# A change to a kernel

A Trainium2 kernel in raw Bass. Each change is traced through the code before it is run; then its result is given, and at the end why.

## The inputs

The reference program's inputs, by name, type and shape:

~~~text
x: float32 [2500, 256]
src: int32 [40000]
dst: int32 [40000]
edge_attr_64: float32 [40000, 64]
edge_type_8: int32 [40000]
edge_weight: float32 [40000]
L0_gnn_basis: float32 [4, 256, 256]
L0_gnn_comp: float32 [8, 4]
L0_gnn_loop_weight: float32 [256, 256]
L0_gnn_bias_param: float32 [256]
L0_ffn_router_w1: float32 [256, 128]
L0_ffn_router_b1: float32 [128]
L0_ffn_router_w2: float32 [128, 6]
L0_ffn_router_b2: float32 [6]
L0_ffn_expert_w1: float32 [6, 256, 256]
L0_ffn_expert_b1: float32 [6, 256]
L0_ffn_expert_w2: float32 [6, 256, 256]
L0_ffn_expert_b2: float32 [6, 256]
L0_ffn_expert_w3: float32 [6, 256, 256]
L0_ffn_expert_b3: float32 [6, 256]
L1_gnn_Wq: float32 [256, 256]
L1_gnn_bq: float32 [256]
L1_gnn_Wk: float32 [256, 256]
L1_gnn_bk: float32 [256]
L1_gnn_Wv: float32 [256, 256]
L1_gnn_bv: float32 [256]
L1_gnn_We: float32 [64, 32]
L1_gnn_be: float32 [32]
L1_gnn_Wo: float32 [256, 256]
L1_gnn_bo: float32 [256]
L1_gnn_ln1_g: float32 [256]
L1_gnn_ln1_b: float32 [256]
L1_gnn_ln2_g: float32 [256]
L1_gnn_ln2_b: float32 [256]
L1_gnn_W1: float32 [256, 1024]
L1_gnn_b1: float32 [1024]
L1_gnn_W2: float32 [1024, 256]
L1_gnn_b2: float32 [256]
L1_gnn_alpha: float32 [1]
L1_gnn_beta: float32 [1]
L1_ffn_router_w: float32 [8, 256]
L1_ffn_w1: float32 [8, 256, 256]
L1_ffn_b1: float32 [8, 256]
L1_ffn_w2: float32 [8, 256, 256]
L1_ffn_b2: float32 [8, 256]
~~~

## The kernel

This version passes the check below. Parts that the changes do not touch are left out, as marked.

~~~python
from contextlib import ExitStack
import concourse.bass as bass
from concourse import mybir
P = 128
N = 2500
NT = -(-N // P)
NP = NT * P
BT = 4
BLK = BT * P
NB = NP // BLK
D = 256
DK = D // P
E = 40000
G = 8
ET = -(-E // (P * G)) * G
EP = ET * P
W = 32
XS = NP // W
KS = ET + XS
ACCW = NP + W
# ... lines 21 to 23 left out
E0 = 6
E1 = 8
H = 8
DH = D // H
ED = 64
FF = 4 * D
FK = FF // P
# ... lines 31 to 36 stand in the diff
ALU = mybir.AluOpType
ACT = mybir.ActivationFunctionType
AX = mybir.AxisListType
COLS = {"rb1": 1, "eb1": 2 * E0, "eb2": 2 * E0, "ln1_g": 2, "ln1_b": 2, "ln2_g": 2, "ln2_b": 2,
        "bo": 2, "gb1": FK, "mb1": 2 * E1}
ROWS = {"bias0": D, "rb2": E0, "qkvb": 3 * D, "b2": D, "alpha": 1, "beta": 1, "comp": NREL * NBASE}
# ... lines 43 to 48 left out
COL, NCOL = places(COLS)
ROW, NROW = places(ROWS)
class Tally:
    def __init__(self, sem, i=0, per=0, base=0):
        self.sem, self.i, self.per, self.n, self.base = sem, i, per, 0, base
    def at(self, n):
        return self.i * self.per + (self.base + n)
    def mark(self, ins):
        ins.then_inc(self.sem, 1)
        self.n += 1
    def wait(self, eng):
        eng.wait_ge(self.sem, self.at(self.n))
    def close(self):
        assert self.n == self.per, (self.n, self.per)
def settle(eng):
    eng.nop(nofuse=True)
def ds(a, n):
# ... lines 66 to 87 stand in the diff
        lastS = m.sb("lastS", [P, ET])
        spanF = m.sb("spanF", [P, ET])
        spanI = m.sb("spanI", [P, ET], I32)
        moreI = m.sb("moreI", [P, ET], I32)
        more = m.sb("more", [P, ET])
        upto = m.sb("upto", [P, ET])
        past = m.sb("past", [P, ET])
        sel = m.sb("sel", [P, ET])
        pidx = m.sb("pidx", [P, 1])
        tidx = m.sb("tidx", [P, ET])
        xt = m.sb("xt", [P, 8])
        winx = m.sb("winx", [P, XS])
# ... lines 100 to 109 stand in the diff
        extra_turned = m.sem("extra_turned")
# ... lines 111 to 138 stand in the diff
                nc.gpsimd.iota(tidx[:, :], [[1, ET]], base=0, channel_multiplier=0, **kw)
                nc.gpsimd.iota(g.rev[:, :], [[-1, E1]], base=E1, channel_multiplier=0, **kw)
                nc.gpsimd.iota(g.tile[:, 0:ET], [[1, ET]], base=0, channel_multiplier=0)
                nc.gpsimd.memset(g.srcI[:, ET:KS + G], 0).then_inc(shapes_ready, 1)
# ... lines 143 to 161 stand in the diff
                    t.wait(dve)
                    for b in range(NBASE):
                        c = ROW["comp"][0] + r * NBASE + b
                        ins = nc.vector.scalar_tensor_tensor(out=g.coef[:, 0:ET, b], in0=hit[:, :], scalar=g.rows[:, c:c + 1],
                                                             in1=g.coef[:, 0:ET, b], op0=ALU.mult, op1=ALU.add)
# ... lines 167 to 209 left out
                nc.vector.tensor_copy(pickl[:, :], xt[:, 7:8].to_broadcast([P, P])).then_inc(extra_ready, 1)
# ... lines 211 to 216 left out
                over = dve.value_load(g.over[0:1, 0:1], min_val=0, max_val=2 * NP)
                with dve.If(over):
                    with dve.Fori(0, XS) as k:
                        tl = dve.value_load(g.tile[0:1, ds(k + ET, 1)], min_val=0, max_val=ET - 1)
                        nc.vector.tensor_tensor(g.dstrel[:, ds(k + ET, 1)], dstF[:, ds(tl, 1)], winx[:, ds(k, 1)], ALU.subtract)
                        nc.vector.tensor_copy(g.coef[:, ds(k + ET, 1), :], g.coef[:, ds(tl, 1), :])
                        nc.vector.tensor_copy(g.srcI[:, ds(k + ET, 1)], g.srcI[:, ds(tl, 1)]).then_inc(moved, 1)
                    dve.wait_ge(moved, XS)
            @block.tensor
            def _(pe):
                pe.wait_ge(picks_ready, 1)
                pe.wait_ge(dst_ready, 1)
                nc.tensor.matmul(psF[:, 0:ET], pick0[:, :], dstF[:, :], start=True, stop=True)
                nc.tensor.matmul(psL[:, 0:ET], pickl[:, :], dstF[:, :], start=True, stop=True).then_inc(ends_ready, 1)
                pe.wait_ge(extra_ready, 1)
                nc.tensor.matmul(psX[:, 0:P], pick0[:, :], g.ident[:, :], start=True, stop=True)
                nc.tensor.matmul(psX[:, P:2 * P], pickl[:, :], g.ident[:, :], start=True, stop=True).then_inc(extra_turned, 1)
# ... lines 234 to 241 left out
def norm_dve(nc, dve, g, nm, t, i, per, k, src, dst, done=None):
# ... lines 243 to 245 left out
        ins = nc.vector.bn_stats(nm.stat[:, q, :], src(q))
# ... lines 247 to 250 left out
        ins = nc.vector.bn_aggr(nm.mv[:, q, :], nm.stat[:, q, :])
# ... lines 252 to 256 left out
        ins = nc.vector.tensor_scalar(dst(q), src(q), nm.mv[:, q, 0:1], nm.rstd[:, q:q + 1], ALU.subtract, ALU.mult)
# ... lines 258 to 269 left out
def stage_self_loop(nc, d, g):
    with ExitStack() as ctx:
# ... lines 272 to 277 left out
        ch = m.sem("chain")
        xn_ready = m.sem("xn_ready")
        turned = m.sem("turned")
        xnT_ready = m.sem("xnT_ready")
        y_ready = m.sem("y_ready")
        stored = m.sem("stored")
# ... lines 284 to 300 left out
            def _(act):
                with act.Fori(0, NB) as i:
                    norm_act(nc, act, g, nm, i, 1, 0)
                    act.wait_ge(turned, i + 1)
                    nc.scalar.copy(xnT[:, :, :], psT[:, :, :]).then_inc(xnT_ready, 1)
            @block.tensor
            def _(pe):
                with pe.Fori(0, NB) as i:
                    pe.wait_ge(xn_ready, i + 1)
                    turn(nc, g, psT, lambda q: xn[:, q, :]).then_inc(turned, 1)
                    pe.wait_ge(xnT_ready, i + 1)
                    for q in range(BT):
                        for k in range(DK):
                            ins = nc.tensor.matmul(psY[:, q, :], xnT[:, k, q * P:(q + 1) * P], g.loopw[:, k, :],
                                                   start=(k == 0), stop=(k == DK - 1))
                    ins.then_inc(y_ready, 1)
            @block.sync
            def _(sp):
                with sp.Fori(0, NB) as i:
                    sp.wait_ge(xn_ready, i + 1)
                    sp.dma_start(d.xn[ds(i * BLK, BLK), :].rearrange("(t p) c -> p t c", p=P), xn[:, :, :]).then_inc(stored, 16)
                sp.wait_ge(stored, 16 * NB)
# ... lines 323 to 339 left out
def edge_loops(nc, eng, g, body):
    with eng.Fori(0, ET // G) as i:
        body(i)
    over = eng.value_load(g.over[0:1, 0:1], min_val=0, max_val=2 * NP)
# ... lines 344 to 346 left out
def stage_gather0(nc, d, g):
    with ExitStack() as ctx:
# ... lines 349 to 351 left out
        oh = m.sb("oh", [P, 2, 4, W])
# ... lines 353 to 360 left out
        cleared = m.sem("cleared")
        with nc.Block() as block:
            @block.scalar
            def _(act):
                first_indices(nc, g, ixs, copied)
                edge_loops(nc, act, g, lambda i: index_copies(nc, act, g, ixs, got, copied, i))
            @block.gpsimd
            def _(pool):
                edge_loops(nc, pool, g, lambda i: gathers(nc, pool, g, xg, ixs, d.xn, got, copied, z_ready, 1, i))
            @block.vector
            def _(dve):
# ... lines 372 to 385 left out
                def body(i):
                    for b in range(G):
                        w = dve.value_load(g.win[0:1, ds(i * G + b, 1)], min_val=0, max_val=NP)
                        dve.wait_ge(z_ready, i * G + (G + b + 1))
                        dve.wait_ge(z_added, i * G + (b + 4))
                        z = g.ZT[:, :, :, ds(w, W)]
                        nc.vector.tensor_tensor(z, psZ[:, b % 4, 0:DK * NBASE * W].rearrange("p (k b w) -> p k b w", k=DK, b=NBASE),
                                                z, ALU.add).then_inc(z_added, 1)
                        if b % 4 == 3:
                            build(i + 1, b // 4)
# ... lines 396 to 399 left out
            def _(pe):
                free_at_first(nc, g, psZ[0:32, 0, 0:32], z_ready, G)
                def body(i):
# ... lines 403 to 414 left out
def stage_bases(nc, d, g):
    with ExitStack() as ctx:
# ... lines 417 to 422 left out
        turned = m.sem("turned")
# ... lines 424 to 444 left out
            def _(act):
                with act.Fori(0, NB) as i:
                    for o in range(DK):
                        act.wait_ge(sums_ready, i * 2 + (o + 1))
                        act.wait_ge(turned, i + 1)
                        nc.scalar.copy(aT[:, o, :], psA[:, o, :]).then_inc(aT_ready, 1)
            @block.vector
            def _(dve):
                nc.vector.memset(g.spare[0:1, 2:3], 0.0).then_inc(added, 1)
                with dve.Fori(0, NB) as i:
                    dve.wait_ge(turned, i + 2)
                    xb = g.x[:, ds(i * BT, BT), :]
                    nc.vector.tensor_tensor(xb, psB[:, :, :], xb, ALU.add).then_inc(added, 1)
def gates_dve(nc, dve, g, r, t, i, n, psL, bias, last):
# ... lines 459 to 461 left out
    def spread(v):
# ... lines 463 to 490 left out
def mix_dve(nc, dve, r, t, n, g1, g2, done):
    def spread(v):
# ... lines 493 to 511 left out
def stage_experts0(nc, d, g):
# ... lines 513 to 515 left out
    with ExitStack() as ctx:
# ... lines 517 to 531 left out
        psC = m.ps("psC", [P, BT, D])
# ... lines 533 to 539 left out
        with nc.Block() as block:
            @block.vector
            def _(dve):
# ... lines 543 to 546 left out
                with dve.Fori(0, NB) as i:
# ... lines 548 to 577 left out
                    for q in range(BT):
                        dve.wait_ge(s.qkv_made, i * BT + (q + 1))
                        R = (psA if q % 2 == 0 else psB)[:, :, :].rearrange("p a c -> p (a c)")
# ... lines 581 to 587 left out
            def _(act):
                with act.Fori(0, NB) as i:
# ... lines 590 to 594 left out
                    for n, (what, e) in enumerate(order):
                        if what == "C":
                            continue
                        for o in range(DK):
                            src, ready, h, done, b = (psA, s.a_ready, h1, s.h1_ready, "eb1") if what == "A" else \
# ... lines 600 to 624 left out
            def _(pe):
                pe.wait_ge(g.weights0, 16 * 3 * E0)
                pe.wait_ge(g.qkv_loaded, 48)
                with pe.Fori(0, NB) as i:
# ... lines 629 to 635 left out
                    for what, e in order:
# ... lines 637 to 653 left out
                        if what == "C":
                            pe.wait_ge(s.h2_ready, i * (2 * E0) + (2 * e + 2))
                            for q in range(BT):
                                if q % 2 == 0:
                                    pe.wait_ge(s.c_used, i * (E0 * BT) + (e * BT + q + 2))
# ... lines 659 to 668 left out
                        if (what, e) == ("B", 1):
                            pe.wait_ge(s.gate_ready, i + 1)
                            pe.wait_ge(s.c_used, i * (E0 * BT) + BT)
# ... lines 672 to 682 left out
                    turn(nc, g, psW, lambda q: xn[:, q, :]).then_inc(s.turned, 1)
                    pe.wait_ge(s.xT_ready, i * 2 + 2)
                    for q in range(BT):
                        R = psA if q % 2 == 0 else psB
# ... lines 687 to 694 left out
            def _(sp):
                load_later(sp, d, g, s.stored)
                with sp.Fori(0, NB) as i:
                    sp.wait_ge(s.qkv_ready, i * BT + 2 * BT)
                    for j, table in ((1, d.k), (2, d.v)):
                        sp.dma_start(table[ds(i * BLK, BLK), :].rearrange("(t p) c -> p t c", p=P),
                                     qkv[:, :, j * D:(j + 1) * D]).then_inc(s.stored, 16)
                    sp.wait_ge(s.q3_ready, i + 1)
                    sp.dma_start(d.q3[ds(i * (3 * BLK), 3 * BLK), :].rearrange("(t p s) c -> p t s c", p=P, s=3),
                                 q3[:, :, :, :]).then_inc(s.stored, 16)
                sp.wait_ge(s.stored, 48 * NB + 16)
def load_later(sp, d, g, stored):
    for j, w in enumerate((d.wq, d.wk, d.wv)):
        sp.dma_start(g.wqkv[:, :, j * D:(j + 1) * D], w.rearrange("(k p) o -> p k o", p=P)).then_inc(g.qkv_loaded, 16)
    sp.dma_start(d.q3[3 * NP:3 * ACCW, :], g.none[0:3 * W, :]).then_inc(stored, 16)
    for dst, src in ((g.f1[:, :, :], d.f1.rearrange("(k p) o -> p k o", p=P)), (g.f2[:, :, :], d.f2.rearrange("(k p) o -> p k o", p=P)),
# ... lines 711 to 713 left out
        sp.dma_start(dst, src).then_inc(g.loaded1, 16)
N_LOADED1 = 8
def stage_scores(nc, d, g):
    with ExitStack() as ctx:
# ... lines 718 to 721 left out
        eft = m.sb("eft", [ED + 1, 2, 4 * P])
# ... lines 723 to 731 left out
        eft_got = [m.sem(f"eft_got{h}") for h in range(2)]
# ... lines 733 to 735 left out
        (s.copied, s.oh3_ready, s.turned, s.ohT_ready, s.ep_made, s.ep_ready, s.q_ready, s.with_ep, s.product,
         s.s_ready, s.ones) = (m.sem(n) for n in names)
        with nc.Block() as block:
            @block.scalar
            def _(act):
                first_indices(nc, g, ixs, s.copied)
                nc.scalar.copy(g.spare[0:1, 12:13], g.eps[0:1, 0:1]).then_inc(s.ohT_ready, 1)
                nc.scalar.copy(g.spare[0:1, 13:14], g.eps[0:1, 0:1]).then_inc(s.ep_ready, 1)
                def body(i):
                    index_copies(nc, act, g, ixs, got, s.copied, i)
                    for h in range(2):
                        act.wait_ge(s.turned, i * 2 + (h + 3))
                        act.wait_ge(s.q_ready, i * 2 + (h + 1))
                        nc.scalar.copy(ohT[:, h, :], psT[h][0:3 * W, 0:4 * P]).then_inc(s.ohT_ready, 1)
                        act.wait_ge(s.ep_made, i * 2 + (h + 3))
                        act.wait_ge(s.with_ep, i * 2 + (h + 1))
                        nc.scalar.copy(epb[:, h, :, :].rearrange("p t c -> p (t c)"), psE[:, 0:4 * DH]).then_inc(s.ep_ready, 1)
                edge_loops(nc, act, g, body)
            @block.gpsimd
            def _(pool):
# ... lines 756 to 781 stand in the diff
                nc.vector.memset(g.spare[0:1, 1:2], 0.0).then_inc(s.with_ep, 2)
                nc.vector.memset(g.spare[0:1, 2:3], 0.0).then_inc(s.product, 2)
                nc.vector.memset(g.spare[0:1, 3:4], 0.0).then_inc(s.s_ready, 1)
                def build(i, h):
                    dve.wait_ge(s.turned, i * 2 + (h + 1))
                    nc.vector.tensor_tensor(oh3[:, h, :, :], g.iota3[:, :].unsqueeze(1).to_broadcast([P, 4, 3 * W]),
                                            g.dstrel[:, ds(i * G + 4 * h, 4)].unsqueeze(2).to_broadcast([P, 4, 3 * W]),
                                            ALU.is_equal).then_inc(s.oh3_ready, 1)
                def body(i):
                    for h in range(2):
# ... lines 792 to 795 left out
                        nc.vector.tensor_tensor(prod[:, h, :, :].rearrange("p t (a c) -> p t a c", c=DH),
                                                kg[:, 4 * h:4 * h + 4, :].rearrange("p t (a c) -> p t a c", c=DH),
                                                epb[:, h, :, :].unsqueeze(2).to_broadcast([P, 4, H, DH]), ALU.add).then_inc(s.with_ep, 1)
                        dve.wait_ge(s.with_ep, i * 2 + (h + 3))
                        dve.wait_ge(s.q_ready, i * 2 + (h + 3))
                        nc.vector.tensor_tensor(prod[:, h, :, :], prod[:, h, :, :], psQ[:, 4 * h:4 * h + 4, :], ALU.mult).then_inc(s.product, 1)
                        dve.wait_ge(s.product, i * 2 + (h + 3))
                        nc.vector.tensor_reduce(g.S[:, ds(i * G + 4 * h, 4), :].rearrange("p t a -> p (t a)"),
                                                prod[:, h, :, :].rearrange("p t (a c) -> p (t a) c", c=DH), AX.X, ALU.add).then_inc(s.s_ready, 1)
# ... lines 805 to 810 left out
                over = dve.value_load(g.over[0:1, 0:1], min_val=0, max_val=2 * NP)
                with dve.If(over):
                    with dve.Fori(ET // G, KS // G) as i:
                        body(i)
                    dve.wait_ge(s.s_ready, 2 * KS // G + 1)
                    with dve.Fori(0, XS) as k:
                        tl = dve.value_load(g.tile[0:1, ds(k + ET, 1)], min_val=0, max_val=ET - 1)
                        Sd = g.S[:, ds(tl, 1), :]
                        nc.vector.tensor_tensor(Sd, Sd, g.S[:, ds(k + ET, 1), :], ALU.add).then_inc(s.s_ready, 1)
                        dve.wait_ge(s.s_ready, k + (2 * KS // G + 2))
# ... lines 821 to 824 left out
            def _(pe):
                pe.wait_ge(s.ones, 1)
# ... lines 827 to 830 left out
                def body(i):
                    for h in range(2):
# ... lines 833 to 836 left out
                        ins.then_inc(s.turned, 1)
                        pe.wait_ge(eft_got[h], i * 64 + 64)
# ... lines 839 to 851 left out
def stage_maximum(nc, d, g):
    NG = -(-ET // P)
    GT = [min(P, ET - P * j) for j in range(NG)]
    L = NG * H * P
    with ExitStack() as ctx:
        m = Mem(nc, ctx, "max")
        R = m.sb("R", [P, NG, H, P])
        M1 = m.sb("M1", [P, NG, H, P])
        flags = m.sb("flags", [P, L + 1])
# ... lines 861 to 863 left out
        same = m.sb("same", [H, ET])
# ... lines 865 to 869 left out
        ps = m.ps("ps", [P, 6, 512])
        psS = m.ps("psS", [P, 512])
        psR = m.ps("psR", [P, 512])
        ch, tn, pk, bk = m.sem("chain"), m.sem("turned"), m.sem("picked"), m.sem("back")
# ... lines 874 to 876 left out
        with nc.Block() as block:
            @block.tensor
            def _(pe):
# ... lines 880 to 889 left out
                for way in range(2):
                    pe.wait_ge(bk, 2 + 2 * way)
                    X, c = (M1, P - 1) if way == 0 else (M1, 0)
# ... lines 893 to 905 left out
            def _(dve):
                t = Tally(ch)
                T = [0]
                def turned(n=1):
# ... lines 910 to 934 left out
                for way in range(2):
# ... lines 936 to 962 left out
                    src = R[:, :, :, c]
# ... lines 964 to 976 left out
            def _(act):
                act.wait_ge(bk, 7)
                nc.scalar.activation(g.S[:, 0:ET, :], g.S[:, 0:ET, :], ACT.Exp)
def stage_gather1(nc, d, g):
    with ExitStack() as ctx:
# ... lines 982 to 984 left out
        oh = m.sb("oh", [P, 2, 4, W])
# ... lines 986 to 990 left out
        (s.copied, s.oh_ready, s.pv_ready, s.o_ready, s.o_added, s.cleared, s.moved) = (m.sem(n) for n in names)
        with nc.Block() as block:
            @block.scalar
            def _(act):
                first_indices(nc, g, ixs, s.copied)
                edge_loops(nc, act, g, lambda i: index_copies(nc, act, g, ixs, got, s.copied, i))
            @block.gpsimd
            def _(pool):
                edge_loops(nc, pool, g, lambda i: gathers(nc, pool, g, vg, ixs, d.v, got, s.copied, s.pv_ready, 4, i))
            @block.vector
            def _(dve):
# ... lines 1002 to 1005 left out
                over = dve.value_load(g.over[0:1, 0:1], min_val=0, max_val=2 * NP)
                with dve.If(over):
                    with dve.Fori(0, XS) as k:
                        tl = dve.value_load(g.tile[0:1, ds(k + ET, 1)], min_val=0, max_val=ET - 1)
# ... lines 1010 to 1016 left out
                def body(i):
# ... lines 1018 to 1039 left out
            def _(pe):
                free_at_first(nc, g, psO[0:32, 3, 0:32], s.o_ready, 2)
                def body(i):
                    for h in range(2):
                        pe.wait_ge(s.oh_ready, i * 2 + (h + 1))
                        pe.wait_ge(s.pv_ready, i * 2 + (h + 3))
                        pe.wait_ge(s.o_added, i * G + (4 * h + 1))
                        for j in range(4):
                            for c in range(3):
                                ins = nc.tensor.matmul(psO[0:VG, h, (j * 3 + c) * W:(j * 3 + c + 1) * W], pv[:, h, j, c * VG:(c + 1) * VG],
                                                       oh[:, h, j, :], start=True, stop=True)
                        ins.then_inc(s.o_ready, 1)
# ... lines 1052 to 1074 left out
            def _(pool):
                nc.gpsimd.memset(head[:, :, :], 1.0).then_inc(s.head_ready, 1)
                pool.wait_ge(s.head_ready, 1)
                first = DH * (D - 2 * VG)
                nc.gpsimd.affine_select(out=head[:, :, :], in_=head[:, :, :], compare_op=ALU.is_ge, fill=0.0, base=first,
                                        pattern=[[VG, 3], [1, VG]], channel_multiplier=-DH).then_inc(s.head_ready, 1)
                pool.wait_ge(s.head_ready, 2)
                nc.gpsimd.affine_select(out=head[:, :, :], in_=head[:, :, :], compare_op=ALU.is_ge, fill=0.0, base=DH - 1 - first,
                                        pattern=[[-VG, 3], [-1, VG]], channel_multiplier=DH).then_inc(s.head_ready, 1)
            @block.sync
            def _(sp):
                for w_sb, w in ((g.mw1, d.mw1), (g.mw2, d.mw2)):
                    for e in range(E1):
                        sp.dma_start(w_sb[:, e, :, :], w[e].rearrange("(k p) o -> p k o", p=P)).then_inc(g.weights1, 16)
# ... lines 1089 to 1171 left out
def stage_experts1(nc, d, g):
# ... lines 1173 to 1175 left out
    with ExitStack() as ctx:
# ... lines 1177 to 1182 left out
        spare = m.sb("spare", [1, DH])
# ... lines 1184 to 1186 left out
        psC = m.ps("psC", [P, BT, D])
# ... lines 1188 to 1192 left out
        with nc.Block() as block:
            @block.vector
            def _(dve):
# ... lines 1196 to 1198 left out
                with dve.Fori(0, NB) as i:
# ... lines 1200 to 1216 left out
                    dve.wait_ge(s.stored, i * 16 + 16)
                    nc.vector.tensor_tensor(acc[:, :, :], psW[:, :, :].rearrange("p a c -> p (a c)").rearrange("p (t c) -> p t c", t=BT),
                                            xn[:, :, :], ALU.add).then_inc(s.acc_ready, 1)
                    dve.wait_ge(s.acc_ready, i + 2)
                    for e in range(E1):
                        for q in range(BT):
# ... lines 1223 to 1225 left out
                            nc.vector.scalar_tensor_tensor(out=acc[:, q, :], in0=psC[:, q, :], scalar=r.gate[:, q, e:e + 1],
                                                           in1=acc[:, q, :], op0=ALU.mult, op1=ALU.add).then_inc(s.c_used, 1)
                    dve.wait_ge(s.c_used, i * (E1 * BT) + (E1 * BT + BT))
                    nc.vector.tensor_tensor(acc[:, :, :], acc[:, :, :], g.x[:, ds(i * BT, BT), :], ALU.add).then_inc(s.out_ready, 1)
                    t.close()
            @block.scalar
            def _(act):
                with act.Fori(0, NB) as i:
                    norm_act(nc, act, g, nm, i, 1, 0)
                    act.wait_ge(s.turned, i + 1)
# ... lines 1236 to 1238 left out
                    for e in range(E1):
# ... lines 1240 to 1243 left out
                        if e == 1:
                            act.wait_ge(s.gate_turned, i + 1)
                            nc.scalar.copy(r.gateT[:, :], psC[0:E1, 0:2, :].rearrange("p a c -> p (a c)")).then_inc(s.gateT_ready, 1)
            @block.tensor
            def _(pe):
                pe.wait_ge(g.weights1, 16 * 2 * E1)
                with pe.Fori(0, NB) as i:
                    pe.wait_ge(s.acc_ready, i + 1)
                    pe.wait_ge(s.xn_ready, i + 1)
                    turn(nc, g, psW, lambda q: xn[:, q, :]).then_inc(s.turned, 1)
# ... lines 1254 to 1290 left out
            def _(sp):
                sp.dma_start(spare[:, :], d.be).then_inc(s.stored, 16)
                with sp.Fori(0, NB) as i:
                    sp.wait_ge(s.out_ready, i + 1)
                    sp.dma_start(d.out[ds(i * BLK, BLK), :].rearrange("(t p) c -> p t c", p=P), acc[:, :, :]).then_inc(s.stored, 16)
                sp.wait_ge(s.stored, 16 * NB + 16)
class Names:
# ... lines 1298 to 1304 stand in the diff
    "wo": ([D, D], F32), "f1": ([D, FF], F32), "f2": ([FF, D], F32), "rt": ([D, E1], F32),
    "mw1": ([E1, D, D], F32), "mw2": ([E1, D, D], F32), "mb2": ([E1, D], F32),
# ... lines 1307 to 1318 stand in the diff
        g.identb = m.sb("identb", [P, P], BF16)
        g.iota = m.sb("iota", [P, W])
        g.iota3 = m.sb("iota3", [P, 3 * W])
        g.rev = m.sb("rev", [P, E1])
        g.eps = m.sb("eps", [P, 1])
        g.spare = m.sb("spare", [1, 16])
        g.none = m.sb("none", [P, D], BF16)
        g.cols = m.sb("cols", [P, NCOL])
        g.rows = m.sb("rows", [P, NROW])
        g.x = m.sb("x", [P, NT, D])
        g.srcI = m.sb("srcI", [P, KS + G], I32)
        g.ew = m.sb("ew", [P, ET])
        g.dstF = m.sb("dstF", [P, ET])
        g.dstrel = m.sb("dstrel", [P, KS + G])
# ... lines 1333 to 1338 stand in the diff
        g.b3 = m.sb("b3", [E0, D])
        g.experts = m.sb("experts", [P, 3 * E0, DK, D])
        g.w1, g.w2, g.w3 = (g.experts[:, j * E0:(j + 1) * E0, :, :] for j in range(3))
        g.mw1, g.mw2 = (g.experts[:, j * E1:(j + 1) * E1, :, :] for j in range(2))
        with ExitStack() as sums:
            ms = Mem(nc, sums, "z0")
# ... lines 1345 to 1350 stand in the diff
            if stages >= 2:
                stage_gather0(nc, d, g)
                stage_bases(nc, d, g)
        if stages < 3:
            debug_out(nc, d, g, stages)
# ... lines 1356 to 1388 left out
def debug_out(nc, d, g, stages, what=None, tiles=NT):
    with ExitStack() as ctx:
        s = ctx.enter_context(nc.semaphore("dbg"))
        with nc.Block() as block:
            @block.sync
            def _(sp):
                sp.dma_start(d.out[0:tiles * P, :].rearrange("(t p) c -> p t c", p=P), (g.x if what is None else what)[:, 0:tiles, :]).then_inc(s, 16)
                sp.wait_ge(s, 16)
                sp.wait_ge(g.weights0, 16 * 3 * E0)
                if stages >= 3:
                    sp.wait_ge(g.loaded1, 16 * N_LOADED1)
                if stages == 5:
                    sp.wait_ge(g.weights1, 16 * 2 * E1)
def edge_columns(a, pad):
    import numpy as np
    return np.ascontiguousarray(np.concatenate([a, np.full(EP - E, pad, a.dtype)]).reshape(ET, P).T)
def layout(i):
    import numpy as np
    def cat(names, shape):
        return np.concatenate([np.asarray(i[n]).reshape(shape) for n in names], axis=1)
    x = np.asarray(i["x"])
    out = {
        "x": np.concatenate([x, np.zeros((NP - N, D), x.dtype)]),
        "src": edge_columns(np.asarray(i["src"]), 0), "dst": edge_columns(np.asarray(i["dst"]), N),
# ... lines 1413 to 1419 stand in the diff
    out["cols"] = np.ascontiguousarray(np.concatenate([np.asarray(i[col[n]]).reshape(-1, P) for n in COLS]).T)
    row = {"bias0": ["L0_gnn_bias_param"], "rb2": ["L0_ffn_router_b2"], "qkvb": ["L1_gnn_bq", "L1_gnn_bk", "L1_gnn_bv"],
           "b2": ["L1_gnn_b2"], "alpha": ["L1_gnn_alpha"], "beta": ["L1_gnn_beta"], "comp": ["L0_gnn_comp"]}
    out["rows"] = np.concatenate([cat(row[n], (1, -1)) for n in ROWS], axis=1)
    for name, source in {"basis": "L0_gnn_basis", "loopw": "L0_gnn_loop_weight", "rw1": "L0_ffn_router_w1", "rw2": "L0_ffn_router_w2",
                         "w1": "L0_ffn_expert_w1", "w2": "L0_ffn_expert_w2", "w3": "L0_ffn_expert_w3", "b3": "L0_ffn_expert_b3",
                         "wq": "L1_gnn_Wq", "wk": "L1_gnn_Wk", "wv": "L1_gnn_Wv", "we": "L1_gnn_We", "wo": "L1_gnn_Wo",
                         "f1": "L1_gnn_W1", "f2": "L1_gnn_W2", "mw1": "L1_ffn_w1", "mw2": "L1_ffn_w2", "mb2": "L1_ffn_b2"}.items():
        out[name] = np.asarray(i[source])
    out["be"] = np.asarray(i["L1_gnn_be"]).reshape(1, DH)
# ... lines 1430 to 1438 left out
~~~

## The check

Each version is built for the chip and then run in the instruction-level simulator with its race detector on. The run must end, and the outputs must be finite and agree with the reference within bounds. A version can fail by a data race, a semaphore race, a deadlock, NaN or inf, wrong values, a read of memory that it has not written, or a refusal by the build. The simulator fills memory that was never written with NaN and refuses most reads of bytes that still belong to an earlier tile.

## Change 1, to the kernel above

~~~diff
--- before.py
+++ after.py
@@ -31,6 +31,7 @@
 EPS = 1e-5
 VG = 88
 BIG = 3.0e38
+LINE = EP // P
 F32 = mybir.dt.float32
 BF16 = mybir.dt.bfloat16
 I32 = mybir.dt.int32
@@ -66,22 +67,225 @@
     return bass.ds(a, n)
 class Mem:
     def __init__(self, nc, ctx, prefix):
-        self.nc, self.ctx, self.prefix = nc, ctx, prefix
+        self.nc, self.ctx, self.prefix, self.cleared = nc, ctx, prefix, []
     def sb(self, name, shape, dt=F32):
         return self.ctx.enter_context(self.nc.sbuf_tensor(f"{self.prefix}_{name}", list(shape), dt))
     def ps(self, name, shape, dt=F32):
         return self.ctx.enter_context(self.nc.psum_tensor(f"{self.prefix}_{name}", list(shape), dt))
+    def cleared_sem(self, name):
+        self.cleared.append(self.nc.alloc_semaphore(name=f"{self.prefix}_{name}"))
+        return self.cleared[-1]
+    def clear(self):
+        self.nc.clear_and_free_semaphores(self.cleared)
     def sem(self, name):
         return self.ctx.enter_context(self.nc.semaphore(f"{self.prefix}_{name}"))
+def stage_load(nc, d, g):
+    with ExitStack() as ctx:
+        m = Mem(nc, ctx, "load")
+        ahead = m.sb("ahead", [P, LINE + 1], I32)
+        down = m.sb("down", [P, LINE])
+        downs = m.sb("downs", [P, 1])
+        ones = m.sb("ones", [P, 1])
+        count = m.sb("count", [1, 1])
+        diag = m.sb("diag", [P, P])
+        psC = m.ps("psC", [P, 512])
+        loaded, line_loaded, chain = m.cleared_sem("loaded"), m.cleared_sem("line_loaded"), m.cleared_sem("chain")
+        diag_ready, downs_ready, counted = m.cleared_sem("diag_ready"), m.cleared_sem("downs_ready"), m.cleared_sem("counted")
+        with nc.Block() as block:
+            @block.sync
+            def _(sp):
+                sp.dma_start(ahead[:, :], d.line).then_inc(line_loaded, 16)
+                for dst, src in ((g.dstI[:, :], d.dst), (g.typI[:, :], d.typ), (g.srcI[:, 0:ET], d.src),
+                                 (g.ew[:, :], d.ew), (g.cols[:, :], d.cols),
+                                 (g.rows[:, :], d.rows.to_broadcast([P, NROW]))):
+                    sp.dma_start(dst, src).then_inc(loaded, 16)
+                for b in range(NB):
+                    sp.dma_start(g.x[:, b * BT:(b + 1) * BT, :],
+                                 d.x[b * BLK:(b + 1) * BLK, :].rearrange("(t p) c -> p t c", p=P)).then_inc(loaded, 16)
+                sp.dma_start(g.basis[:, :, :, :], d.basis.rearrange("b (k p) o -> p b k o", p=P)).then_inc(loaded, 16)
+                sp.dma_start(g.loopw[:, :, :], d.loopw.rearrange("(k p) o -> p k o", p=P)).then_inc(loaded, 16)
+                sp.dma_start(g.rw1[:, :, :], d.rw1.rearrange("(k p) o -> p k o", p=P)).then_inc(loaded, 16)
+                sp.dma_start(g.rw2[:, :], d.rw2).then_inc(loaded, 16)
+                sp.dma_start(g.b3[:, :], d.b3).then_inc(loaded, 16)
+                for w_sb, w in ((g.w1, d.w1), (g.w2, d.w2), (g.w3, d.w3)):
+                    for e in range(E0):
+                        sp.dma_start(w_sb[:, e, :, :], w[e].rearrange("(k p) o -> p k o", p=P)).then_inc(g.weights0, 16)
+                sp.wait_ge(line_loaded, 16)
+                sp.wait_ge(loaded, 16 * (6 + NB + 5))
+            @block.gpsimd
+            def _(pool):
+                nc.gpsimd.iota(diag[:, :], [[-1, P]], base=0, channel_multiplier=1,
+                               allow_small_or_imprecise_dtypes=True).then_inc(diag_ready, 1)
+            @block.vector
+            def _(dve):
+                t = Tally(chain)
+                nc.vector.memset(ones[:, :], 1.0)
+                nc.vector.memset(g.eps[:, :], EPS)
+                dve.wait_ge(diag_ready, 1)
+                nc.vector.tensor_scalar(g.ident[:, :], diag[:, :], 0.0, None, ALU.is_equal)
+                nc.vector.tensor_scalar(g.identb[:, :], diag[:, :], 0.0, None, ALU.is_equal)
+                dve.wait_ge(line_loaded, 16)
+                t.mark(nc.vector.tensor_tensor(down[:, :], ahead[:, 0:LINE], ahead[:, 1:LINE + 1], ALU.is_gt))
+                t.wait(dve)
+                nc.vector.tensor_reduce(downs[:, :], down[:, :], AX.X, ALU.add).then_inc(downs_ready, 1)
+                dve.wait_ge(counted, 1)
+                t.mark(nc.vector.tensor_copy(count[:, :], psC[0:1, 0:1]))
+                t.wait(dve)
+                nc.vector.tensor_scalar(g.flags[:, 0:1], count[:, :], 0.0, None, ALU.is_gt)
+                nc.vector.tensor_scalar(g.flags[:, 1:2], count[:, :], 0.0, None, ALU.is_equal)
+            @block.tensor
+            def _(pe):
+                pe.wait_ge(downs_ready, 1)
+                nc.tensor.matmul(psC[0:1, 0:1], downs[:, :], ones[:, :], start=True, stop=True).then_inc(counted, 1)
+        m.clear()
+        nc.all_engine_barrier()
+def stage_sort(nc, d, g):
+    RN = 512
+    with ExitStack() as ctx:
+        m = Mem(nc, ctx, "sort")
+        nodes = m.sb("nodes", [P, NP])
+        oh = m.sb("oh", [P, NP], BF16)
+        junk = m.sb("junk", [P, NP])
+        base = m.sb("base", [P, NP])
+        hist = m.sb("hist", [P, NP])
+        onesb = m.sb("onesb", [P, P], BF16)
+        below = m.sb("below", [P, P])
+        same = m.sb("same", [P, P])
+        wide = m.sb("wide", [P, P])
+        dstF = m.sb("dstF", [P, ET])
+        col = m.sb("col", [P, 1])
+        part = m.sb("part", [P, 3])
+        rank = m.sb("rank", [P, ET])
+        place = m.sb("place", [P, 1], I32)
+        rec = m.sb("rec", [P, 4 + P])
+        efT = m.sb("efT", [ED, P])
+        psR = m.ps("psR", [P, NP])
+        psD = m.ps("psD", [P, 512])
+        shapes_ready, chain, zeroed = m.cleared_sem("shapes_ready"), m.cleared_sem("chain"), m.cleared_sem("zeroed")
+        wide_ready, spread, seen, counted = m.cleared_sem("wide_ready"), m.cleared_sem("spread"), m.cleared_sem("seen"), m.cleared_sem("counted")
+        ef_got, rec_ready, scattered = m.cleared_sem("ef_got"), m.cleared_sem("rec_ready"), m.cleared_sem("scattered")
+        chain2, chain3, back, turned, efT_ready, stored = (m.cleared_sem(n) for n in
+                                                           ("chain2", "chain3", "back", "turned", "efT_ready", "stored"))
+        with nc.Block() as block:
+            @block.gpsimd
+            def _(pool):
+                with pool.If(pool.value_load(g.flags[0:1, 0:1], min_val=0, max_val=1)):
+                    kw = dict(allow_small_or_imprecise_dtypes=True)
+                    nc.gpsimd.iota(nodes[:, :], [[1, NP]], base=0, channel_multiplier=0, **kw)
+                    nc.gpsimd.iota(below[:, :], [[-1, P]], base=0, channel_multiplier=1, **kw).then_inc(shapes_ready, 1)
+                    with pool.Fori(0, ET) as t:
+                        pool.wait_ge(rec_ready, t + 1)
+                        settle(pool)
+                        nc.gpsimd.indirect_dma_start(d.sorted[:, :], bass.IndirectOffsetOnAxis(ap=place[:, 0:1], axis=0),
+                                                     rec[:, 0:4 + ED], None).then_inc(scattered, 16)
+                    pool.wait_ge(scattered, 16 * ET)
+            @block.sync
+            def _(sp):
+                with sp.If(sp.value_load(g.flags[0:1, 0:1], min_val=0, max_val=1)):
+                    sp.wait_ge(zeroed, 1)
+                    sp.dma_start(rec[:, 4:4 + ED], d.ef[0:P, :]).then_inc(ef_got, 16)
+                    with sp.Fori(1, ET) as t:
+                        sp.wait_ge(scattered, t * 16)
+                        settle(sp)
+                        sp.dma_start(rec[:, 4:4 + ED], d.ef[ds(t * P, P), :]).then_inc(ef_got, 16)
+                    sp.wait_ge(ef_got, 16 * ET)
+                    sp.wait_ge(scattered, 16 * ET)
+                    with sp.Fori(0, ET) as t:
+                        sp.wait_ge(chain3, t + 1)
+                        settle(sp)
+                        sp.dma_start(rec[:, 0:4 + ED], d.sorted[ds(t * P, P), :]).then_inc(back, 16)
+                        sp.wait_ge(efT_ready, t + 1)
+                        settle(sp)
+                        sp.dma_start(d.efs[:, ds(t * P, P)], efT[:, :]).then_inc(stored, 16)
+                    sp.wait_ge(back, 16 * ET)
+                    sp.wait_ge(stored, 16 * ET)
+            @block.vector
+            def _(dve):
+                with dve.If(dve.value_load(g.flags[0:1, 0:1], min_val=0, max_val=1)):
+                    nc.vector.memset(onesb[:, :], 1.0)
+                    nc.vector.memset(rec[:, :], 0.0).then_inc(zeroed, 1)
+                    nc.vector.memset(hist[:, :], 0.0)
+                    nc.vector.memset(g.spare[0:1, 0:1], 0.0).then_inc(chain, 1)
+                    dve.wait_ge(shapes_ready, 1)
+                    nc.vector.tensor_scalar(junk[:, 0:P], below[:, :], 0.0, None, ALU.is_gt).then_inc(zeroed, 1)
+                    dve.wait_ge(zeroed, 2)
+                    nc.vector.tensor_copy(below[:, :], junk[:, 0:P])
+                    nc.vector.tensor_copy(dstF[:, :], g.dstI[:, :]).then_inc(zeroed, 1)
+                    dve.wait_ge(zeroed, 3)
+                    with dve.Fori(0, ET) as i:
+                        t = Tally(chain, i, 5, 1)
+                        t.wait(dve)
+                        t.mark(nc.vector.tensor_copy(col[:, :], dstF[:, ds(i, 1)]))
+                        t.wait(dve)
+                        nc.vector.tensor_copy(wide[:, :], col[:, :].to_broadcast([P, P])).then_inc(wide_ready, 1)
+                        t.mark(nc.vector.tensor_scalar(oh[:, :], nodes[:, :], col[:, 0:1], None, ALU.is_equal))
+                        t.wait(dve)
+                        nc.vector.scalar_tensor_tensor(out=junk[:, :], in0=nodes[:, :], scalar=col[:, 0:1], in1=hist[:, :],
+                                                       op0=ALU.is_equal, op1=ALU.mult, accum_out=part[:, 0:1]).then_inc(seen, 1)
+                        dve.wait_ge(spread, i + 1)
+                        t.mark(nc.vector.scalar_tensor_tensor(out=same[:, :], in0=psD[:, 0:P], scalar=col[:, 0:1], in1=below[:, :],
+                                                              op0=ALU.is_equal, op1=ALU.mult, accum_out=part[:, 1:2]))
+                        t.wait(dve)
+                        dve.wait_ge(seen, i + 1)
+                        t.mark(nc.vector.tensor_tensor(rank[:, ds(i, 1)], part[:, 0:1], part[:, 1:2], ALU.add))
+                        dve.wait_ge(counted, i + 1)
+                        t.mark(nc.vector.tensor_tensor(hist[:, :], hist[:, :], psR[:, :], ALU.add))
+                        t.close()
+                    dve.wait_ge(chain, 5 * ET + 1)
+                    t = Tally(chain2)
+                    t.mark(nc.vector.memset(base[:, :], 0.0))
+                    t.wait(dve)
+                    t.mark(nc.vector.tensor_tensor_scan(junk[:, :], hist[:, :], base[:, :], 0.0, ALU.add, ALU.add))
+                    t.wait(dve)
+                    t.mark(nc.vector.tensor_tensor(base[:, :], junk[:, :], hist[:, :], ALU.subtract))
+                    with dve.Fori(0, ET) as i:
+                        t = Tally(chain2, i, 3, 3)
+                        t.wait(dve)
+                        t.mark(nc.vector.tensor_copy(col[:, :], dstF[:, ds(i, 1)]))
+                        t.wait(dve)
+                        t.mark(nc.vector.scalar_tensor_tensor(out=junk[:, :], in0=nodes[:, :], scalar=col[:, 0:1], in1=base[:, :],
+                                                              op0=ALU.is_equal, op1=ALU.mult, accum_out=part[:, 0:1]))
+                        t.wait(dve)
+                        dve.wait_ge(ef_got, i * 16 + 16)
+                        nc.vector.tensor_tensor(place[:, :], part[:, 0:1], rank[:, ds(i, 1)], ALU.add)
+                        for c, from_ in enumerate((g.srcI, g.dstI, g.typI, g.ew)):
+                            ins = nc.vector.tensor_copy(rec[:, c:c + 1], from_[:, ds(i, 1)])
+                        ins.then_inc(rec_ready, 1)
+                        dve.wait_ge(rec_ready, i + 1)
+                        t.mark(nc.vector.tensor_copy(g.spare[0:1, 5:6], g.eps[0:1, 0:1]))
+                        t.close()
+                    nc.vector.memset(g.spare[0:1, 1:2], 0.0).then_inc(chain3, 1)
+                    with dve.Fori(0, ET) as i:
+                        dve.wait_ge(back, i * 16 + 16)
+                        for c, to in enumerate((g.srcI, g.dstI, g.typI, g.ew)):
+                            nc.vector.tensor_copy(to[:, ds(i, 1)], rec[:, c:c + 1])
+                        dve.wait_ge(turned, i + 1)
+                        nc.vector.tensor_copy(efT[:, :], psD[0:ED, 0:P]).then_inc(efT_ready, 1)
+                        dve.wait_ge(stored, i * 16 + 16)
+                        nc.vector.memset(g.spare[0:1, 2:3], 0.0).then_inc(chain3, 1)
+            @block.tensor
+            def _(pe):
+                with pe.If(pe.value_load(g.flags[0:1, 0:1], min_val=0, max_val=1)):
+                    pe.wait_ge(zeroed, 1)
+                    with pe.Fori(0, ET) as i:
+                        pe.wait_ge(wide_ready, i + 1)
+                        nc.tensor.matmul(psD[:, 0:P], wide[:, :], g.ident[:, :], start=True, stop=True).then_inc(spread, 1)
+                        pe.wait_ge(seen, i + 1)
+                        for j in range(NP // RN):
+                            ins = nc.tensor.matmul(psR[:, j * RN:(j + 1) * RN], onesb[:, :], oh[:, j * RN:(j + 1) * RN],
+                                                   start=True, stop=True)
+                        ins.then_inc(counted, 1)
+                    with pe.Fori(0, ET) as i:
+                        pe.wait_ge(back, i * 16 + 16)
+                        nc.tensor.transpose(psD[:, 0:P], rec[:, 4:4 + P], g.ident[:, :]).then_inc(turned, 1)
+        m.clear()
+        nc.all_engine_barrier()
 def stage_tables(nc, d, g):
     with ExitStack() as ctx:
         m = Mem(nc, ctx, "tab")
-        dstI = m.sb("dstI", [P, ET], I32)
-        typI = m.sb("typI", [P, ET], I32)
         dstF = g.dstF
         typF = m.sb("typF", [P, ET])
         hit = m.sb("hit", [P, ET])
-        diag = m.sb("diag", [P, P])
         pick0 = m.sb("pick0", [P, P])
         pickl = m.sb("pickl", [P, P])
         firstS = m.sb("firstS", [P, ET])
@@ -100,10 +304,8 @@
         psF = m.ps("psF", [P, 512])
         psL = m.ps("psL", [P, 512])
         psX = m.ps("psX", [P, 512])
-        loaded = m.sem("loaded")
         shapes_ready = m.sem("shapes_ready")
         ch = m.sem("chain")
-        ident_ready = m.sem("ident_ready")
         picks_ready = m.sem("picks_ready")
         ends_ready = m.sem("ends_ready")
         extra_ready = m.sem("extra_ready")
@@ -111,28 +313,9 @@
         dst_ready = m.sem("dst_ready")
         moved = m.sem("moved")
         with nc.Block() as block:
-            @block.sync
-            def _(sp):
-                for dst, src in ((dstI[:, :], d.dst), (typI[:, :], d.typ), (g.srcI[:, 0:ET], d.src),
-                                 (g.ew[:, :], d.ew), (g.cols[:, :], d.cols),
-                                 (g.rows[:, :], d.rows.to_broadcast([P, NROW]))):
-                    sp.dma_start(dst, src).then_inc(loaded, 16)
-                for b in range(NB):
-                    sp.dma_start(g.x[:, b * BT:(b + 1) * BT, :],
-                                 d.x[b * BLK:(b + 1) * BLK, :].rearrange("(t p) c -> p t c", p=P)).then_inc(loaded, 16)
-                sp.dma_start(g.basis[:, :, :, :], d.basis.rearrange("b (k p) o -> p b k o", p=P)).then_inc(loaded, 16)
-                sp.dma_start(g.loopw[:, :, :], d.loopw.rearrange("(k p) o -> p k o", p=P)).then_inc(loaded, 16)
-                sp.dma_start(g.rw1[:, :, :], d.rw1.rearrange("(k p) o -> p k o", p=P)).then_inc(loaded, 16)
-                sp.dma_start(g.rw2[:, :], d.rw2).then_inc(loaded, 16)
-                sp.dma_start(g.b3[:, :], d.b3).then_inc(loaded, 16)
-                for w_sb, w in ((g.w1, d.w1), (g.w2, d.w2), (g.w3, d.w3)):
-                    for e in range(E0):
-                        sp.dma_start(w_sb[:, e, :, :], w[e].rearrange("(k p) o -> p k o", p=P)).then_inc(g.weights0, 16)
-                sp.wait_ge(loaded, 16 * (6 + NB + 5))
             @block.gpsimd
             def _(pool):
                 kw = dict(allow_small_or_imprecise_dtypes=True)
-                nc.gpsimd.iota(diag[:, :], [[-1, P]], base=0, channel_multiplier=1, **kw)
                 nc.gpsimd.iota(g.iota[:, :], [[1, W]], base=0, channel_multiplier=0, **kw)
                 nc.gpsimd.iota(g.iota3[:, :], [[1, W], [0, 3]], base=0, channel_multiplier=0, **kw)
                 nc.gpsimd.iota(pidx[:, :], [[0, 1]], base=0, channel_multiplier=1, **kw)
@@ -143,19 +326,14 @@
             @block.vector
             def _(dve):
                 t = Tally(ch)
-                nc.vector.memset(g.eps[:, :], EPS)
                 nc.vector.memset(g.none[:, :], 0.0)
                 nc.vector.memset(g.coef[:, :, :], 0.0)
                 t.mark(nc.vector.memset(g.dstrel[:, ET:KS + G], -1.0))
                 dve.wait_ge(shapes_ready, 1)
-                nc.vector.tensor_scalar(g.ident[:, :], diag[:, :], 0.0, None, ALU.is_equal)
-                nc.vector.tensor_scalar(g.identb[:, :], diag[:, :], 0.0, None, ALU.is_equal).then_inc(ident_ready, 1)
-                dve.wait_ge(ident_ready, 1)
                 nc.vector.tensor_copy(pick0[:, :], g.ident[:, 0:1].to_broadcast([P, P]))
                 nc.vector.tensor_copy(pickl[:, :], g.ident[:, P - 1:P].to_broadcast([P, P])).then_inc(picks_ready, 1)
-                dve.wait_ge(loaded, 16 * (6 + NB + 5))
-                nc.vector.tensor_copy(dstF[:, :], dstI[:, :]).then_inc(dst_ready, 1)
-                t.mark(nc.vector.tensor_copy(typF[:, :], typI[:, :]))
+                nc.vector.tensor_copy(dstF[:, :], g.dstI[:, :]).then_inc(dst_ready, 1)
+                t.mark(nc.vector.tensor_copy(typF[:, :], g.typI[:, :]))
                 t.wait(dve)
                 for r in range(NREL):
                     t.mark(nc.vector.tensor_scalar(hit[:, :], typF[:, :], float(r), None, ALU.is_equal))
@@ -756,26 +934,31 @@
                 edge_loops(nc, pool, g, lambda i: gathers(nc, pool, g, kg, ixs, d.k, got, s.copied, s.with_ep, 4, i))
             @block.sync
             def _(sp):
-                def body(i, extra):
+                def body(i, extra, features):
                     for h in range(2):
                         sp.wait_ge(s.ep_made, i * 2 + (h + 1))
                         if not extra:
-                            sp.dma_start(eft[0:ED, h, :], d.eft[:, ds((i * G + 4 * h) * P, 4 * P)]).then_inc(eft_got[h], 64)
+                            sp.dma_start(eft[0:ED, h, :], features[:, ds((i * G + 4 * h) * P, 4 * P)]).then_inc(eft_got[h], 64)
                         for j in range(4):
                             b = 4 * h + j
                             if extra:
                                 tl = sp.value_load(g.tile[0:1, ds(i * G + b, 1)], min_val=0, max_val=ET - 1)
-                                sp.dma_start(eft[0:ED, h, j * P:(j + 1) * P], d.eft[:, ds(tl * P, P)]).then_inc(eft_got[h], 16)
+                                sp.dma_start(eft[0:ED, h, j * P:(j + 1) * P], features[:, ds(tl * P, P)]).then_inc(eft_got[h], 16)
                             w = sp.value_load(g.win[0:1, ds(i * G + b, 1)], min_val=0, max_val=NP)
                             if j == 0:
                                 sp.wait_ge(s.q_ready, i * 2 + (h + 1))
                             sp.dma_start(qw[:, b, :], d.q3[ds(w * 3, 3 * W), :]).then_inc(qw_got[b], 16)
-                with sp.Fori(0, ET // G) as i:
-                    body(i, False)
-                over = sp.value_load(g.over[0:1, 0:1], min_val=0, max_val=2 * NP)
-                with sp.If(over):
-                    with sp.Fori(ET // G, KS // G) as i:
-                        body(i, True)
+                def steps(features):
+                    with sp.Fori(0, ET // G) as i:
+                        body(i, False, features)
+                    over = sp.value_load(g.over[0:1, 0:1], min_val=0, max_val=2 * NP)
+                    with sp.If(over):
+                        with sp.Fori(ET // G, KS // G) as i:
+                            body(i, True, features)
+                with sp.If(sp.value_load(g.flags[0:1, 1:2], min_val=0, max_val=1)):
+                    steps(d.eft)
+                with sp.If(sp.value_load(g.flags[0:1, 0:1], min_val=0, max_val=1)):
+                    steps(d.efs)
             @block.vector
             def _(dve):
                 nc.vector.memset(eft[ED:ED + 1, :, :], 1.0).then_inc(s.ones, 1)
@@ -1298,7 +1481,7 @@
     pass
 IN = {
     "x": ([NP, D], F32), "src": ([P, ET], I32), "dst": ([P, ET], I32), "typ": ([P, ET], I32), "ew": ([P, ET], F32),
-    "eft": ([ED, EP], F32), "cols": ([P, NCOL], F32), "rows": ([1, NROW], F32),
+    "line": ([P, LINE + 1], I32), "ef": ([EP, ED], F32), "eft": ([ED, EP], F32), "cols": ([P, NCOL], F32), "rows": ([1, NROW], F32),
     "basis": ([NBASE, D, D], F32), "loopw": ([D, D], F32), "rw1": ([D, RH], F32), "rw2": ([RH, E0], F32),
     "w1": ([E0, D, D], F32), "w2": ([E0, D, D], F32), "w3": ([E0, D, D], F32), "b3": ([E0, D], F32),
     "wq": ([D, D], F32), "wk": ([D, D], F32), "wv": ([D, D], F32), "we": ([ED, DH], F32), "be": ([1, DH], F32),
@@ -1307,12 +1490,14 @@
 }
 def program(nc, stages=99):
     d, g = Names(), Names()
-    (d.x, d.src, d.dst, d.typ, d.ew, d.eft, d.cols, d.rows, d.basis, d.loopw, d.rw1, d.rw2, d.w1, d.w2, d.w3, d.b3,
+    (d.x, d.src, d.dst, d.typ, d.ew, d.line, d.ef, d.eft, d.cols, d.rows, d.basis, d.loopw, d.rw1, d.rw2, d.w1, d.w2, d.w3, d.b3,
      d.wq, d.wk, d.wv, d.we, d.be, d.wo, d.f1, d.f2, d.rt, d.mw1, d.mw2, d.mb2) = \
         (nc.dram_tensor(f"in_{name}", shape, dt, kind="ExternalInput").ap() for name, (shape, dt) in IN.items())
     d.out = nc.dram_tensor("out_0", [NP, D], F32, kind="ExternalOutput").ap()
     d.xn, d.k, d.v = (nc.dram_tensor(f"table_{name}", [NP, D], F32).ap() for name in ("xn", "k", "v"))
     d.q3 = nc.dram_tensor("table_q3", [3 * ACCW, D], BF16).ap()
+    d.sorted = nc.dram_tensor("sorted_edges", [EP, 4 + ED], F32).ap()
+    d.efs = nc.dram_tensor("sorted_features", [ED, EP], F32).ap()
     with ExitStack() as ctx:
         m = Mem(nc, ctx, "g")
         g.ident = m.sb("ident", [P, P])
@@ -1333,6 +1518,7 @@
         g.win = m.sb("win", [1, KS], I32)
         g.tile = m.sb("tile", [1, KS], I32)
         g.over = m.sb("over", [1, 1], I32)
+        g.flags = m.sb("flags", [1, 2], I32)
         g.weights0 = m.sem("weights0")
         g.rw1 = m.sb("rw1", [P, DK, RH])
         g.rw2 = m.sb("rw2", [P, E0])
@@ -1345,6 +1531,10 @@
             g.coef = ms.sb("coef", [P, KS + G, NBASE])
             g.basis = ms.sb("basis", [P, NBASE, DK, D])
             g.loopw = ms.sb("loopw", [P, DK, D])
+            g.dstI = ms.sb("dstI", [P, ET], I32)
+            g.typI = ms.sb("typI", [P, ET], I32)
+            stage_load(nc, d, g)
+            stage_sort(nc, d, g)
             stage_tables(nc, d, g)
             stage_self_loop(nc, d, g)
             g.ZT = ms.sb("ZT", [P, DK, NBASE, ACCW])
@@ -1413,7 +1603,11 @@
         "typ": edge_columns(np.asarray(i["edge_type_8"]), 0), "ew": edge_columns(np.asarray(i["edge_weight"]), 0),
     }
     ef = np.asarray(i["edge_attr_64"])
-    out["eft"] = np.ascontiguousarray(np.concatenate([ef, np.zeros((EP - E, ED), ef.dtype)]).T)
+    out["ef"] = np.concatenate([ef, np.zeros((EP - E, ED), ef.dtype)])
+    out["eft"] = np.ascontiguousarray(out["ef"].T)
+    dst = np.asarray(i["dst"])
+    line = np.concatenate([dst, np.full(EP + 1 - E, N, dst.dtype)])
+    out["line"] = np.ascontiguousarray(np.concatenate([line[:EP].reshape(P, LINE), line[LINE:][::LINE].reshape(P, 1)], axis=1))
     col = {"rb1": "L0_ffn_router_b1", "eb1": "L0_ffn_expert_b1", "eb2": "L0_ffn_expert_b2", "ln1_g": "L1_gnn_ln1_g",
            "ln1_b": "L1_gnn_ln1_b", "ln2_g": "L1_gnn_ln2_g", "ln2_b": "L1_gnn_ln2_b", "bo": "L1_gnn_bo",
            "gb1": "L1_gnn_b1", "mb1": "L1_ffn_b1"}
~~~

### Trace

1. Hunks in order.
- `LINE = EP // P` = 320. `Mem` gains `cleared_sem` and `clear`.
- New `stage_load`: the loads leave `stage_tables`; `diag`, `g.ident`, `g.identb`, `g.eps`, a count of descents in `psC`, and `g.flags[0:1, 0:2]`.
- New `stage_sort`: counting sort under `If(flags[0])`; psR, psD, `rec`, `place`, DRAM `d.sorted` and `d.efs`.
- `stage_tables` loses the sync block, `diag`, `loaded`, `ident_ready`; `dstI` and `typI` become `g.dstI`, `g.typI`.
- `stage_scores`: the sync body takes `features` and runs under one of two `If`s.
- `IN`, `program`, `layout`: `line`, `ef`, new tensors, two stage calls.

2. Numbers: NP = 2560, ET = 320, EP = 40960, NB = 5. `line` has 40961 entries. `line[LINE:][::LINE]` takes indices 320, 640, ..., 40960: 128 values, so `[P, 321]` matches `IN`. The last column holds the first element of the next row; for the last row it is the pad N. The pad does not create a descent, since every dst is below N.

3. `stage_load` on DVE. `down` waits for `line_loaded` 16, its only DMA. `t.wait` gives chain 1 before the reduce. `ones` is written earlier on the same FIFO queue than the reduce that raises `downs_ready`, so PE reads finished data. The matmul has K=128, M=1, N=1 and writes `psC[0:1, 0:1]`. The copy is marked and waited at chain 2, then both flags are written as int32. Exactly one flag is 1. `loaded` totals 16 * (6 + 5 + 5) and is awaited in full by SP.

4. Do readers elsewhere see flags and loads without a wait? The flag writes carry no increment. The readers are in a later Block, behind a Block end, `m.clear()` and `nc.all_engine_barrier()`. The removed waits (`loaded`, `ident_ready`) protected `dstI`, `typI`, `g.rows`, `g.ident`; their writers now finish in the earlier Block. `g.eps` is also written there. Every name read in `stage_tables` retains a writer.

5. Are the clears ordered with increments? In load, both DMA counters reach totals awaited by SP. In sort, `scattered`, `ef_got`, `back`, `stored` are all awaited at 16 * 320 = 5120 inside the same `If`. No DMA increment remains when the Block ends. `g.weights0` is not in `cleared`.

6. Sort, first loop on DVE. Setup: `onesb`, `rec`, `hist`, chain = 1; `below` is rewritten from `junk` after zeroed 2; `dstF` is finished at zeroed 3. `nodes` precedes `below` on the Pool queue, whose last iota increments `shapes_ready`.
Trip 0: wait chain 1; col gives 2; wait 2; `wide` raises `wide_ready` 1; oh gives 3; wait 3; hist lookup raises `seen` 1; wait `spread` 1; `same` gives 4; wait 4 and seen 1; rank gives 5; wait `counted` 1; hist add gives 6. Trip 1 waits 5+1 = 6. Trip 319 ends at 1601, and the wait after the loop is 5*320+1 = 1601. Five marks match `per=5`.

7. PE against DVE in that loop. psR is 10240 bytes, five banks, and the five matmuls take 512 columns each, one bank each; psD is a sixth. Can PE write psR while DVE adds it into hist? PE passes `seen` i+1 only after DVE passed chain 5i+1, which includes the previous hist add. Can PE overwrite psD under the `same` read? The next `wide_ready` follows the same chain wait. While PE fills psR, DVE may read psD, a different bank. `oh` and `wide` are rewritten only after `counted` and `spread` of the previous trip. All closed.

8. Arithmetic. `psD[p,j] = wide[j,p]`, the dst of edge j on every partition. `below[p,j]` is p > j. So `part[:,1]` counts earlier equal edges in the tile, and `part[:,0]` those in earlier tiles; hist is the same on every partition since onesb sums all. The scan minus hist is exclusive. Places are a permutation of 0..40959, exact in fp32, and unique within a scatter, as the Trainium skill's DMA page requires of scatter indices. Pads with dst 2500 fit within 2560.

9. Second loop. chain2 is 3 before it; trip 0 waits 3, marks 4, 5, 6; trip 1 waits 6. SP loads tile 0 after zeroed 1 into `rec[:, 4:68]`, disjoint from DVE's columns 0:4. Does DVE overwrite `rec` or `place` under scatter i-1? DVE waits `ef_got` 16i+16, and SP issues load i only after `scattered` 16i. Scatter i follows `rec_ready` i+1, with `place` written earlier on DVE. Only one DMA is in flight per semaphore, so partial counts, which that same DMA page warns about, cannot mix.

10. Third loop. SP holds `scattered` 5120 before reading `d.sorted`, and chain3 1 comes after DVE's last `rec_ready` wait. Trip 0: load, `back` 16; PE transposes `rec[:, 4:132]`. Were columns 68:132 written? Yes, by `memset(rec[:, :], 0.0)`. `turned` 1, efT copy, `efT_ready` 1, store 16, then chain3 2. The next reload of rec waits chain3 2, later than the PE read and the DVE copies. The spare memset of the next trip also follows it. psD, `efT` and `rec` are closed. The last store is awaited at 5120.

11. `d.efs` holds features by column t*128+p, the same order as the reloaded columns, and `g.srcI`, `g.dstI`, `g.typI`, `g.ew` are rewritten from the same rows. The int to fp32 round trip stays below 2^24.

12. `stage_scores`: exactly one `steps` executes, so SP issues the same counts for `eft_got` and `qw_got` as formerly. Both `If`s read `g.flags` on partition 0, written in `stage_load`. Code doubles on SP; nothing printed bounds its registers.

13. Operands. Pool touches only SBUF and DRAM. The indirect DMA is issued from Pool, plain DMAs from SP without casts. PSUM outputs are fp32 written by PE. `scalar_tensor_tensor` has one PSUM input. The bf16 `oh` holds 0 and 1, exact.

14. Space. Sort adds four 10240-byte arrays plus 5120 and small ones, about 50 KiB, before ZT exists. ZT is larger at 20736 bytes per base. `g.dstI` and `g.typI` now stay live beside ZT: 2560 bytes of growth. The total at `stage_gather0` cannot be formed from the printed lines.

15. Weighed: no fault follows from the printed lines. The riskiest new access is the reuse of `rec` across scatter and reload, closed by `sp.wait_ge(scattered, t * 16)`, `sp.wait_ge(scattered, 16 * ET)` and `sp.wait_ge(chain3, t + 1)`. The remaining doubts are the unseen space total and builder limits on the doubled SP code. A pass is forecast.

Verdict before the run: it passes the check (chance of passing: 76 in 100).

### Result

The version passed the check.

## Why change 1 passed

A near version failed with a semaphore race:

~~~text
SemaphoreRace: DVE (I-452) increments semaphore 102:tab_chain from 0 to 1 but is not ordered after Pool (I-437), which cleared it: on hardware the increment may land before that and be discarded.
~~~

From that version to this one:

~~~diff
--- before.py
+++ after.py
@@ -139,4 +139,5 @@
                 nc.tensor.matmul(psC[0:1, 0:1], downs[:, :], ones[:, :], start=True, stop=True).then_inc(counted, 1)
         m.clear()
+        nc.all_engine_barrier()
 def stage_sort(nc, d, g):
     RN = 512
@@ -279,4 +280,5 @@
                         nc.tensor.transpose(psD[:, 0:P], rec[:, 4:4 + P], g.ident[:, :]).then_inc(turned, 1)
         m.clear()
+        nc.all_engine_barrier()
 def stage_tables(nc, d, g):
     with ExitStack() as ctx:
~~~

The place where the near version broke is the seam after an `m.clear()`. `cleared_sem` allocates semaphores, and `clear` hands them to `clear_and_free_semaphores`, so a later stage may be given the same ones.

The near version lacked both `nc.all_engine_barrier()` lines. Its message says that DVE (I-452) raised semaphore 102, `tab_chain`, from 0 to 1 with no order after Pool (I-437), which cleared it. In `stage_tables` the first increment of that semaphore is `t.mark(nc.vector.memset(g.dstrel[:, ET:KS + G], -1.0))`. It stands before `dve.wait_ge(shapes_ready, 1)`, so nothing there holds DVE behind Pool. The clear is likely the one that ends `stage_sort`, since `stage_tables` follows it; the message does not name the stage.

The barrier after `m.clear()` makes every engine meet Pool after the clear, before any of them raises a reused semaphore. The barrier after `stage_load` guards the seam into `stage_sort` in the same way; removing only one of the two was not run.

The deciding rule comes from the message: an increment must be ordered after the clear of its semaphore, or hardware may discard it. The Trainium skill's big-picture page adds that the engines run in parallel and synchronise only through semaphores. A lost increment would leave `tab_chain` one short of its waits, so a hang is likely; not run.

The trace in hindsight. The forecast was right, but the deciding seam was only half examined. 

Step 5 asked whether the clears are ordered with increments and counted only those that come before a clear, such as 16 * 320 = 5120. It never asked about the first increment after it. Step 4 cited `nc.all_engine_barrier()`, but for the reads of `g.flags` and the loads. Step 15 then ranked the reuse of `rec` as riskiest, while the near run broke at the reused semaphore.

Step 2 rested on a guess that every dst is below N. The pass settles the space total left open in step 14 and the builder's acceptance of the doubled SP code from step 12. It does not show which branch of `g.flags` ran.

To carry over. When a change clears and frees semaphores between stages, find the first increment each engine makes in the next stage and check that it is ordered after the clear, here by a barrier, as well as checking that all earlier increments have landed.
